# A change to a kernel

A Trainium2 kernel in raw Bass for eight cores. Each change is traced through the code before it is run; then its result is given, and at the end why.

## The inputs

The reference program's inputs, by name, type and shape, before any split over the cores:

~~~text
x: float32 [64, 64, 256]
ctx_1024: float32 [64, 64, 128]
fside_BxSx2_0: float32 [64, 64, 2]
L0_attn_Wq: float32 [256, 256]
L0_attn_bq: float32 [256]
L0_attn_Wk: float32 [256, 256]
L0_attn_bk: float32 [256]
L0_attn_Wv: float32 [256, 256]
L0_attn_bv: float32 [256]
L0_attn_Wo: float32 [256, 256]
L0_attn_bo: float32 [256]
L0_xattn_Wq: float32 [256, 256]
L0_xattn_Wkv: float32 [128, 512]
L0_xattn_Wout: float32 [256, 256]
L0_xattn_bout: float32 [256]
L0_ffn_w_gate: float32 [1024, 256]
L0_ffn_w_up: float32 [1024, 256]
L0_ffn_w_down: float32 [256, 1024]
~~~

## The kernel

This version passes the check below. Parts that the changes do not touch are left out, as marked.

~~~python
from contextlib import ExitStack
import concourse.bass as bass
from concourse import mybir
F32 = mybir.dt.float32
F32R = mybir.dt.float32r
F16 = mybir.dt.float16
BF16 = mybir.dt.bfloat16
ALU = mybir.AluOpType
ACT = mybir.ActivationFunctionType
AX_X = mybir.AxisListType.X
P = 128
NCORES = 8
SEQ = 64
NSEQ = 64 // NCORES
E = 256
CTX = 128
HID = 1024
TOK = 256
NT = NSEQ * SEQ // TOK
BPT = TOK // SEQ
NP = TOK // P
NG = 8
EC = E // P
ROWS = E // NG
VW = 64
LN_EPS = 1e-5
M_CLAMP = 60000.0
TWO_PI = (6.28125, 0.0019350051879882812, 3.0199159819149963e-07)
INV_TWO_PI = 0.15915494309189535
ROUND = 12582912.0
PI_IN = 3.1415925
HALF_PI = 1.5707963267948966
HPJ = 2
JOBS = HID // P // HPJ
ANGLES = NT * TOK * 8 // P
PACK = {"bqk": 2 * EC, "s_heads": 2, "x_heads": 4, "mask_q": SEQ, "mask_k": SEQ, "ident": P}
ROPE = {"rope_cols": 2, "pos": ANGLES}
def waits_alone(eng):
    eng.nop(nofuse=True)
class Weights:
    def __init__(self, nc, ctx, name, raw, loaded, parts=None, scale={}):
        self.nc, self.raw, self.loaded, self.scale = nc, raw, loaded, scale
        self.hi, self.lo = {}, {}
        for n, w in raw.items():
            if parts is None:
                self.hi[n], self.lo[n] = (ctx.enter_context(nc.sbuf_tensor(f"{name}_{n}_{part}", list(w.shape), F32R))[:]
# ... lines 47 to 51 left out
        self.hi_done = ctx.enter_context(nc.semaphore(f"{name}_high"))
        self.lo_done = {n: ctx.enter_context(nc.semaphore(f"{name}_{n}_low")) for n in raw}
    def __getitem__(self, n):
        return self.hi[n], self.lo[n]
    def split_high(self, act, n, p=0):
        k = self.pieces[n][p]
        act.wait_ge(self.loaded[n], 16)
        self.nc.scalar.activation(self.hi[n][:, k], self.raw[n][:, k], ACT.Copy,
                                  scale=self.scale.get(n, 1.0)).then_inc(self.hi_done, 1)
    def split_low(self, eng, unit, n, p=0):
        k = self.pieces[n][p]
        names = list(self.pieces)
        before = sum(len(self.pieces[m]) for m in names[:names.index(n)])
        eng.wait_ge(self.hi_done, before + p + 1)
        lo, raw, hi = self.lo[n][:, k], self.raw[n][:, k], self.hi[n][:, k].bitcast(F32)
        if n in self.scale:
            unit.scalar_tensor_tensor(lo, raw, self.scale[n], hi, ALU.mult, ALU.subtract).then_inc(self.lo_done[n], 1)
        else:
            unit.tensor_tensor(lo, raw, hi, ALU.subtract).then_inc(self.lo_done[n], 1)
    def wait(self, eng, *names):
        for n in names:
            eng.wait_ge(self.lo_done[n], len(self.pieces[n]))
class Norm:
    def __init__(self, sem):
        self.y = sem("residual_added")
        self.var = sem("variance_step")
        self.rstd = sem("rstd_done")
        self.new = sem("normed")
# ... lines 80 to 84 left out
        self.SPLIT = 3 * ROWS
        self.ROWS_M = self.SPLIT + const_rows
        self.ROWS_X = self.ROWS_M + 1
        self.NX = heads * SEQ // 512
        self.STEPS = NP * self.NX
# ... lines 90 to 95 left out
        self.vproj = sem("v_projected")
# ... lines 97 to 99 left out
        self.kr = [sem(f"k_rows_loaded{t}") for t in range(NT)]
        self.const_rows = sem("const_rows_loaded")
        self.spread = [sem(f"q_spread_{n}") for n in ("act", "dve")]
        self.mscore = sem("max_scores")
        self.mx = sem("maxima")
# ... lines 105 to 113 left out
        self.ahi = sem("attn_high")
# ... lines 115 to 125 left out
            self.rot = sem("rotated")
    def spreads(self, who):
        return (range(self.G - 3), range(max(0, self.G - 3), self.G))[who]
def decoder_layer(nc, a, out):
    with ExitStack() as ctx:
        build(nc, ctx, a, out)
def build(nc, ctx, a, out):
    def sb(name, shape, dt):
        return ctx.enter_context(nc.sbuf_tensor(name, shape, dt))
    def ps(name):
        return ctx.enter_context(nc.psum_tensor(name, [P, 512], F32))
    def sem(name):
        return ctx.enter_context(nc.semaphore(name))
    S = Attention(lambda n: sem(f"s_{n}"), 16, 6, False)
    C = Attention(lambda n: sem(f"x_{n}"), 32, 0, True)
    F = Norm(lambda n: sem(f"f_{n}"))
    Q3 = [sb(f"q3_{t}", [P, 4096], F32) for t in range(NT)]
    PT = [sb(f"probs{r}", [P, 2048], F32) for r in range(NP)]
    K3 = {L: sb(f"{n}_k3", [P, NT, 1024], F32) for L, n in ((S, "s"), (C, "x"))}
# ... lines 145 to 153 left out
    mx = [sb(f"maxima{t}", [P, C.MCOL], F32) for t in range(NT)]
    mT = [sb(f"maxima_t{t}", [C.MCOL, P], F16) for t in range(NT)]
    rec = sb("sums_inv", [P, NP, C.heads // 2, 2], F32)
    On = sb("attn", [P, NP, 2, P], F32)
    aT = [sb(f"attn_t_{part}", [P, NP, 2, P], F32R) for part in ("hi", "lo")]
    stats = sb("stats", [P, NT, NP, 6], F32)
    mv = sb("mean_var", [P, NT, NP, 2], F32)
    rstd = sb("rstd", [P, NT, NP], F32)
    minus_half = sb("minus_half", [P, 1], F32)
    ident_bf = sb("ident_bf", [P, P], BF16)
    mask_q, mask_k = (sb(n, [P, 512], BF16) for n in ("mask_q", "mask_k"))
    biases = sb("biases", [P, 3, E], F32)
    bv_bc, s_bo, x_bo = (biases[:, i] for i in range(3))
    angle = sb("angles", [P, 4, ANGLES], F32)
    pack = sb("small_inputs", [P, sum(PACK.values())], F32)
    rope_pack = sb("rope_inputs", [P, sum(ROPE.values())], F32)
    part = {}
    for buf, widths in ((pack, PACK), (rope_pack, ROPE)):
        at = 0
        for n, width in widths.items():
            part[n] = buf[:, at:at + width]
            at += width
# ... lines 176 to 185 left out
    def chunks(w, k):
        return w.rearrange("p (k n) -> p k n", k=k)
    def cut(buf, at, k, n):
        return buf[:, at:at + k * n].rearrange("p (k n) -> p k n", k=k)
# ... lines 190 to 196 left out
    cw = Weights(nc, ctx, "x", {"wk": cut(late[0], 512, 1, E), "wv": cut(late[0], 768, 1, E),
                                "wq": cut(late[1], 0, EC, E), "wo": cut(late[1], 512, EC, E)},
                 {"wk": s_late[0], "wv": s_late[0], "wq": s_late[1], "wo": s_late[1]})
    fw = Weights(nc, ctx, "f", {"wg": cut(Q3[0], 2048, EC, HID), "wu": cut(Q3[1], 2048, EC, HID),
                                **{f"wd{i}": cut(late[i], 0, HID // P // 2, E) for i in range(2)}}, s_fw)
    W = {S: sw, C: cw}
    psJ = [ps(f"chain{t}") for t in range(NT)]
    psX = [ps(f"scores{i}") for i in range(2)]
    psM = [ps(f"max_scores{i}") for i in range(2)]
    psO = [ps(f"pv{r}") for r in range(NP)]
    s_x = [sem(f"x_loaded{t}") for t in range(NT)]
    s_ctx = sem("ctx_loaded")
    s_tok = sem("tok_loaded")
    s_pack = sem("small_inputs_loaded")
    s_const = sem("biases_loaded")
    s_table = sem("cos_sin_stored")
    s_cs = sem("cos_sin_loaded")
    s_set = sem("minus_half_set")
    s_vset = sem("value_buffers_set")
    s_rope = sem("rope_inputs_loaded")
    s_mask = sem("masks_cast")
    s_first = sem("first_activations")
    s_chi, s_clo = sem("ctx_high"), sem("ctx_low")
    s_angle = sem("angle_step")
    s_sines = sem("cos_sin_made")
# ... lines 222 to 225 left out
    s_store = sem("out_stored")
    def q3(L, t):
        n = NG * BPT * L.G * SEQ
        return Q3[t][:].bitcast(F16)[0:L.ROWS_X, 0:n].rearrange("p (g b q) -> p g b q", g=NG, b=BPT)
    def k3(L, t):
        return K3[L][:, t].bitcast(F16)[0:L.ROWS_X, :].rearrange("p (g n) -> p g n", g=NG)
    def vb(L, t):
        return Vb[t][:, 0:NP * (L.heads * L.VS + VW)].rearrange("p (r n) -> p r n", r=NP)
    def values(L, t, b):
        return vb(L, t)[b * SEQ:(b + 1) * SEQ, :, 0:L.heads * L.VS].rearrange("p r (h w) -> p r h w", w=L.VS)[
            :, :, :, b * (L.d + 1):(b + 1) * (L.d + 1)]
    def po(L, pr):
        return psO[pr][:, 0:L.OW * L.heads // 2].rearrange("p (h w) -> p h w", w=L.OW)[:, :, 0:L.VS].rearrange(
            "p h (b e) -> p h b e", e=L.d + 1)
    def j2(bank):
        return bank[:].rearrange("p (c n) -> p c n", c=2)
    def attn_ps(t, pr):
        return psJ[t][:, bass.ts(pr, 2 * P)].rearrange("p (b r q) -> p b r q", b=2, r=2)
    def before(L, t):
        return (L, t - 1) if t else (S, NT - 1) if L is C else None
# ... lines 246 to 249 left out
    def wait_spread(eng, L, t):
        for who in range(2):
            eng.wait_ge(L.spread[who], (t + 1) * len(L.spreads(who)))
            waits_alone(eng)
    def gate_bank(n):
        return (psM, psX)[n % 2]
    def max_banks(t):
        return psM if t else psM + psX
    def last_product(L, t, pr):
        if L is F and t == NT - 1 and pr:
            return psO[pr][:, 0:E]
        return psJ[t][:, bass.ts(pr, E)]
    block = ctx.enter_context(nc.Block())
    def shift_row(eng, L, t):
        eng.wait_ge(L.mt, t + 1)
        waits_alone(eng)
        eng.dma_start(q3(L, t)[L.ROWS_M:L.ROWS_X], mT[t][0:L.MCOL]).then_inc(L.mrow[t], 16)
    @block.sync
    def _(sp):
        def move_rows(L, t, o):
            for part, done in enumerate((L.hi[o], L.lo[o])):
                sp.wait_ge(done, EC * (t + 1) if L is S else t + 1)
                waits_alone(sp)
                sp.dma_start(scratch[L][t, o, part].rearrange("r g n -> g r n"),
                             part16[o][t][:, part].rearrange("p c n -> p (c n)")).then_inc(L.scr[o][t], 16)
        def load_rows(L, t, o):
            sp.wait_ge(L.scr[o][t], 32)
            waits_alone(sp)
            both, high = (scratch[L][t, o, 0:n].rearrange("a r g n -> (a r) (g n)") for n in (2, 1))
            if o:
                to, done = k3(L, t), L.kr[t]
                sp.dma_start(to[0:ROWS].rearrange("p g n -> p (g n)"), high).then_inc(done, 16)
                sp.dma_start(to[ROWS:3 * ROWS].rearrange("p g n -> p (g n)"), both).then_inc(done, 16)
            else:
                if L is C:
                    wait_spread(sp, S, t)
                to, done = Qr[t][:].rearrange("p g n -> p (g n)"), L.qr[t]
                sp.dma_start(to[0:2 * ROWS], both).then_inc(done, 16)
                sp.dma_start(to[2 * ROWS:3 * ROWS], high).then_inc(done, 16)
        def store(t):
            for pr in range(NP):
                sp.wait_ge(F.new, NP * t + pr + 1)
                waits_alone(sp)
                sp.dma_start(x_out[t][:, pr], res[t][:, pr]).then_inc(s_store, 16)
        def load_late(i):
            sp.dma_start(late[i], a["late_w"][i]).then_inc(s_late[i], 16)
        def load_ffn(n):
            sp.dma_start(fw.raw[n], chunks(a[f"f_{n}"], EC)).then_inc(s_fw[n], 16)
        def load_ffn_down(i):
            if i:
                cw.wait(sp, "wq", "wo")
            else:
                sw.wait(sp, "wo")
                cw.wait(sp, "wk", "wv")
            waits_alone(sp)
            n = HID // P // 2
            sp.dma_start(fw.raw[f"wd{i}"], chunks(a["f_wd"], HID // P)[:, i * n:(i + 1) * n]).then_inc(s_fw[f"wd{i}"], 16)
        def load_x(t):
            sp.dma_start(x_raw[t], chunks(a["x_T"][t], EC)).then_inc(s_x[t], 16)
        load_x(0)
        sp.dma_start(s_raw["wq"], chunks(a["s_wq"], EC)).then_inc(s_w["wq"], 16)
        sp.dma_start(pack[:], a["small"]).then_inc(s_pack, 16)
        sp.dma_start(s_raw["wk"], chunks(a["s_wk"], EC)).then_inc(s_w["wk"], 16)
        load_x(1)
        sp.dma_start(s_raw["wv"], chunks(a["s_wv"], EC)).then_inc(s_w["wv"], 16)
        sp.dma_start(biases[:], a["biases"]).then_inc(s_const, 16)
        sp.dma_start(K3[C][:, :, 0:TOK], a["ctx_T"].rearrange("p (t n) -> p t n", t=NT)).then_inc(s_ctx, 16)
        load_late(0)
        move_rows(S, 0, 0)
        move_rows(S, 0, 1)
        load_rows(S, 0, 0)
        move_rows(S, 1, 0)
        load_rows(S, 0, 1)
        move_rows(S, 1, 1)
        load_rows(S, 1, 0)
        load_rows(S, 1, 1)
        sp.dma_start(stream[:].rearrange("p t r e -> p (t r) e"), chunks(a["x_tok"], NT * NP))\
            .then_inc(s_tok, 16)
        sp.wait_ge(S.mt, 1)
        waits_alone(sp)
        load_late(1)
        load_ffn("wg")
        load_ffn("wu")
        move_rows(C, 0, 1)
        shift_row(sp, S, 1)
        load_rows(C, 0, 1)
        move_rows(C, 1, 1)
        load_rows(C, 1, 1)
        for i in range(2):
            load_ffn_down(i)
        for t in range(NT):
            move_rows(C, t, 0)
            load_rows(C, t, 0)
        shift_row(sp, C, 1)
# ... lines 344 to 347 left out
    def _(pool):
        def store_angles():
            pool.wait_ge(s_sines, 2)
            waits_alone(pool)
            for k in range(2):
                pool.dma_start(table[:, k].rearrange("r (b n) -> b r n", n=ANGLES),
                             angle[:, 2 + k]).then_inc(s_table, 16)
        def load_angles():
            pool.wait_ge(s_table, 32)
            waits_alone(pool)
            pool.dma_start(cs[:].rearrange("p k n -> p (k n)"), table.rearrange("(o c) k n -> o c (k n)", o=1)
                         .to_broadcast([P // 8, 8, 2 * NT * TOK])).then_inc(s_cs, 16)
        def zero_values(L, t):
            if L is C:
                pool.wait_ge(S.pv, NP * (t + 1))
            nc.gpsimd.memset(vb(L, t), 0.0).then_inc(s_vset, 1)
            n = (NT * (L is C) + t) * 3
            pool.wait_ge(s_vset, n + 1)
            for b in range(2):
                nc.gpsimd.memset(values(L, t, b)[:, :, :, L.d:L.d + 1], 1.0).then_inc(s_vset, 1)
                pool.wait_ge(s_vset, n + 2 + b)
        def ctx_input(t):
            pool.wait_ge(s_ctx, 16)
            nc.gpsimd.tensor_copy(cx[t][0][:], ctx_raw[t]).then_inc(s_chi, 1)
            pool.wait_ge(s_chi, t + 1)
            nc.gpsimd.tensor_tensor(cx[t][1][:], ctx_raw[t], cx[t][0][:].bitcast(F32), ALU.subtract).then_inc(s_clo, 1)
        def by_cos(u):
            pool.wait_ge(C.plain, u + 1)
            if u == 0:
                pool.wait_ge(s_cs, 16)
            if u:
                pool.wait_ge(C.rot, u)
            nc.gpsimd.tensor_tensor(rot[:, 2].rearrange("p (c n) -> p c n", c=EC),
                                    rot[:, 0].rearrange("p (c n) -> p c n", c=EC),
                                    cs[:, 0:1, bass.ts(u % NT, TOK)].to_broadcast([P, EC, TOK]),
                                    ALU.mult).then_inc(C.cos, 1)
        def out_bias(L, t):
            if L is S:
                pool.wait_ge(s_tok, 16)
            else:
                pool.wait_ge(C.xtr, t + 1)
            bias = (s_bo if L is S else x_bo).rearrange("p (o n) -> p o n", o=1)
            nc.gpsimd.tensor_tensor(res[t], res[t], bias.to_broadcast([P, NP, E]), ALU.add).then_inc(L.xb, 1)
        def inverse_deviation(L, t, pr):
            pool.wait_ge(L.var, 3 * (NP * t + pr + 1))
            waits_alone(pool)
            nc.gpsimd.tensor_tensor(rstd[:, t, pr:pr + 1], rstd[:, t, pr:pr + 1], minus_half[:],
                                    ALU.pow).then_inc(L.rstd, 1)
        def hidden_low(t, j):
            n = JOBS * t + j
            pool.wait_ge(f_hhi, n + 1)
            nc.gpsimd.tensor_tensor(h_parts[j][1], hid[n % 2].rearrange("p (h n) -> p h n", h=HPJ),
                                    h_parts[j][0].bitcast(F32), ALU.subtract).then_inc(f_hlo, 1)
        nc.gpsimd.memset(minus_half[:], -0.5).then_inc(s_set, 1)
        pool.wait_ge(s_set, 1)
        for t in range(NT):
            zero_values(S, t)
        pool.dma_start(K3[S][S.SPLIT:S.ROWS_X].bitcast(F16), a["s_k_rows"].to_broadcast([7, NT, NG * TOK]))\
            .then_inc(S.const_rows, 16)
        pool.dma_start(q3(S, 0)[S.SPLIT:S.ROWS_M], a["q_rows"]).then_inc(S.const_rows, 16)
        store_angles()
        load_angles()
        for t in range(NT):
            ctx_input(t)
        cw.split_low(pool, nc.gpsimd, "wk")
        pool.wait_ge(S.vproj, NT)
        waits_alone(pool)
        pool.dma_start(q3(S, 1)[S.SPLIT:S.ROWS_M], a["q_rows"]).then_inc(S.const_rows, 16)
        pool.wait_ge(s_clo, NT)
        waits_alone(pool)
        pool.dma_start(K3[C][C.SPLIT:C.ROWS_X].bitcast(F16), a["x_k_rows"].to_broadcast([1, NT, NG * TOK]))\
            .then_inc(C.const_rows, 16)
        by_cos(0)
        cw.split_low(pool, nc.gpsimd, "wv")
        sw.split_low(pool, nc.gpsimd, "wo")
        by_cos(1)
        pool.wait_ge(s_const, 16)
        out_bias(S, 0)
        out_bias(S, 1)
        fw.split_low(pool, nc.gpsimd, "wg", 0)
        fw.split_low(pool, nc.gpsimd, "wg", 1)
        zero_values(C, 0)
        inverse_deviation(S, 0, 0)
        inverse_deviation(S, 0, 1)
        zero_values(C, 1)
        inverse_deviation(S, 1, 0)
        by_cos(2)
        inverse_deviation(S, 1, 1)
        by_cos(3)
        fw.split_low(pool, nc.gpsimd, "wd0")
        fw.split_low(pool, nc.gpsimd, "wd1")
        out_bias(C, 0)
        out_bias(C, 1)
        inverse_deviation(C, 0, 0)
# ... lines 442 to 456 left out
    def _(act):
        def high(t, o):
            act.wait_ge(S.qkproj[o], t + 1)
            bank = (psJ, psM)[o][t]
            for ch in range(EC):
                nc.scalar.activation(part16[o][t][:, 0, ch], bank[:, bass.ts(ch, TOK)], ACT.Identity,
                                     bias=bqk[:, o, ch:ch + 1]).then_inc(S.hi[o], 1)
        def plain(u):
            o, t = 1 - u // NT, u % NT
            act.wait_ge(C.qkproj[o], t + 1)
            if u:
                act.wait_ge(C.swap, u)
                act.wait_ge(C.cos, u)
            bank = (psJ, psO)[o][t]
            nc.scalar.activation(rot[:, 0], bank[:], ACT.Copy, scale=1.0 if o else C.d ** -0.5).then_inc(C.plain, 1)
        def rot_high(u):
            o, t = 1 - u // NT, u % NT
            act.wait_ge(C.rot, u + 1)
            act.wait_ge(S.scr[o][t], 32)
            nc.scalar.activation(part16[o][t][:, 0].rearrange("p c n -> p (c n)"), rot[:, 1],
                                 ACT.Copy).then_inc(C.hi[o], 1)
        def spread_q(L, t):
            act.wait_ge(L.qr[t], 32)
            if L is C:
                act.wait_ge(S.xscore, S.STEPS * (t + 1))
                fw.wait(act, ("wg", "wu")[t])
            for h in L.spreads(0):
                nc.scalar.activation(q3(L, t)[0:L.SPLIT, :, :, bass.ts(h, SEQ)].rearrange("r g b q -> r (g b) q"),
                                     Qr[t][:].rearrange("r g (b q) -> r (g b) q", q=SEQ), ACT.Copy,
                                     scale=head_rows[L][:, h:h + 1]).then_inc(L.spread[0], 1)
        def probs(L, t, k):
            pr, x = divmod(k, L.NX)
            act.wait_ge(L.xscore, t * L.STEPS + k + 1)
            prev = before(L, t)
            if prev:
                act.wait_ge(prev[0].pv, NP * prev[1] + pr + 1)
            if L is C and t == 0 and x == L.NX // 2:
                fw.wait(act, f"wd{pr}")
            nc.scalar.activation(PT[pr][:, bass.ts(x, 512)], psX[k % 2][:], ACT.Exp).then_inc(L.exp, 1)
        def attn_high(L, t, pr):
            act.wait_ge(L.atr, NP * t + pr + 1)
            prev = before(L, t)
            if prev:
                act.wait_ge(prev[0].proj, NP * prev[1] + pr + 1)
            nc.scalar.activation(aT[0][:, pr].rearrange("p r (b q) -> p b r q", b=2), attn_ps(t, pr),
                                 ACT.Copy).then_inc(L.ahi, 1)
        def input_high(tr, done, t):
            act.wait_ge(tr, t + 1)
            nc.scalar.activation(xs[t][0][:], j2(psJ[t]), ACT.Copy).then_inc(done, 1)
        def place_v(t):
            act.wait_ge(C.vproj, t + 1)
            act.wait_ge(s_vset, 3 * (NT + t + 1))
            for b in range(2):
                rows = slice(b * SEQ, (b + 1) * SEQ)
                nc.scalar.activation(values(C, t, b)[:, :, :, 0:C.d],
                                     psM[t][rows, :].rearrange("p (r h e) -> p r h e", r=NP, e=C.d),
                                     ACT.Copy).then_inc(C.vb, 1)
        def gate_tanh(t, j):
            n = JOBS * t + j
            act.wait_ge(f_gate, n + 1)
            if n == 0:
                act.wait_ge(S.xscore, NT * S.STEPS)
            if n > 1:
                act.wait_ge(f_act, n - 1)
            nc.scalar.activation(th[n % 2], gate_bank(n)[0][:], ACT.Tanh, scale=0.5).then_inc(f_tanh, 1)
        def hidden_high(t, j):
            n = JOBS * t + j
            act.wait_ge(f_hid, n + 1)
            if t:
                act.wait_ge(f_down, NP * (n - JOBS + 1))
            elif j == 0:
                act.wait_ge(S.proj, NP * NT)
            nc.scalar.activation(h_parts[j][0], hid[n % 2].rearrange("p (h n) -> p h n", h=HPJ),
                                 ACT.Copy).then_inc(f_hhi, 1)
# ... lines 531 to 533 left out
        act.wait_ge(s_angle, 9)
        nc.scalar.activation(angle[:, 3], angle[:, 0], ACT.Sin, scale=rope_cols[:, 1:2]).then_inc(s_sines, 1)
        nc.scalar.activation(angle[:, 2], angle[:, 2], ACT.Sin).then_inc(s_sines, 1)
        nc.scalar.activation(first_act[:, 1:2], minus_half[:], ACT.Exp).then_inc(s_first, 1)
        act.wait_ge(s_pack, 16)
        high(0, 0)
        high(0, 1)
        high(1, 0)
        high(1, 1)
        cw.split_high(act, "wk")
        cw.split_high(act, "wv")
        sw.split_high(act, "wo")
        plain(0)
        shift_row(act, S, 0)
        plain(1)
        probs(S, 0, 0)
        probs(S, 0, 1)
        rot_high(0)
        probs(S, 0, 2)
        probs(S, 0, 3)
        fw.split_high(act, "wg", 0)
        attn_high(S, 0, 0)
        fw.split_high(act, "wg", 1)
        rot_high(1)
        probs(S, 1, 0)
        probs(S, 1, 1)
        attn_high(S, 0, 1)
        for n in ("wq", "wo"):
            cw.split_high(act, n)
        probs(S, 1, 2)
        probs(S, 1, 3)
        attn_high(S, 1, 0)
        fw.split_high(act, "wu", 0)
        input_high(C.xtr, C.xhi, 0)
        attn_high(S, 1, 1)
        fw.split_high(act, "wu", 1)
        plain(2)
        place_v(0)
        rot_high(2)
        input_high(C.xtr, C.xhi, 1)
        plain(3)
        place_v(1)
# ... lines 576 to 602 left out
    def _(dve):
        def low(t, o):
            dve.wait_ge(S.hi[o], EC * (t + 1))
            bank = (psJ, psM)[o][t]
            for ch in range(EC):
                nc.vector.scalar_tensor_tensor(part16[o][t][:, 1, ch], bank[:, bass.ts(ch, TOK)],
                                               bqk[:, o, ch:ch + 1], part16[o][t][:, 0, ch],
                                               ALU.add, ALU.subtract).then_inc(S.lo[o], 1)
        def swapped(u):
            dve.wait_ge(C.plain, u + 1)
            if u:
                dve.wait_ge(C.lo[1 - (u - 1) // NT], (u - 1) % NT + 1)
            waits_alone(dve)
            nc.vector.stream_shuffle(rot[:, 1], rot[:, 0], [n ^ 1 for n in range(32)]).then_inc(C.swap, 1)
        def by_sin(u):
            dve.wait_ge(C.swap, u + 1)
            if u == 0:
                dve.wait_ge(s_cs, 16)
            nc.vector.tensor_tensor(rot[:, 1].rearrange("p (c n) -> p c n", c=EC),
                                    rot[:, 1].rearrange("p (c n) -> p c n", c=EC),
                                    cs[:, 1:2, bass.ts(u % NT, TOK)].to_broadcast([P, EC, TOK]),
                                    ALU.mult).then_inc(C.sin, 1)
        def rotated(u):
            dve.wait_ge(C.sin, u + 1)
            dve.wait_ge(C.cos, u + 1)
            nc.vector.tensor_tensor(rot[:, 1], rot[:, 1], rot[:, 2], ALU.add).then_inc(C.rot, 1)
        def rot_low(u):
            o, t = 1 - u // NT, u % NT
            dve.wait_ge(C.hi[o], t + 1)
            nc.vector.tensor_tensor(part16[o][t][:, 1].rearrange("p c n -> p (c n)"), rot[:, 1],
                                    part16[o][t][:, 0].rearrange("p c n -> p (c n)"),
                                    ALU.subtract).then_inc(C.lo[o], 1)
        def place_v(t):
            dve.wait_ge(S.vproj, t + 1)
            if t == 0:
                dve.wait_ge(s_vset, 3 * NT)
            for b in range(2):
                rows = slice(b * SEQ, (b + 1) * SEQ)
                bias = bv_bc[rows].rearrange("p (r h e) -> p r h e", r=1, e=S.d)
                nc.vector.tensor_tensor(values(S, t, b)[:, :, :, 0:S.d],
                                        psX[t][rows, :].rearrange("p (r h e) -> p r h e", r=NP, e=S.d),
                                        bias.to_broadcast([SEQ, NP, S.heads, S.d]), ALU.add).then_inc(S.vb, 1)
        def spread_q(L, t):
            dve.wait_ge(L.qr[t], 32)
            if L is C:
                dve.wait_ge(S.xscore, S.STEPS * (t + 1))
                fw.wait(dve, ("wg", "wu")[t])
            for h in L.spreads(1):
                nc.vector.tensor_scalar(q3(L, t)[0:L.SPLIT, :, :, bass.ts(h, SEQ)].rearrange("r g b q -> r (g b) q"),
                                        Qr[t][:].rearrange("r g (b q) -> r (g b) q", q=SEQ),
                                        head_rows[L][:, h:h + 1], None, ALU.mult).then_inc(L.spread[1], 1)
        def maxima(L, t, m):
            dve.wait_ge(L.mscore, t * L.STEPS + m + 1)
            if m == 0 and L is C:
                dve.wait_ge(S.mtr, t + 1)
            nc.vector.tensor_reduce(mx[t][:, bass.ts(m, 8)], max_banks(t)[m % len(max_banks(t))][:].rearrange("p (c k) -> p c k", k=SEQ),
                                    AX_X, ALU.max).then_inc(L.mx, 1)
        def shifts(L, t):
            dve.wait_ge(L.mtr, t + 1)
            if L is C:
                dve.wait_ge(S.mrow[t], 16)
            nc.vector.tensor_scalar(mT[t][0:L.MCOL], psJ[t][0:L.MCOL, 0:P], M_CLAMP, -M_CLAMP,
                                    ALU.min, ALU.max).then_inc(L.mt, 1)
        def normalise(L, t, pr):
            n = NP * t + pr + 1
            dve.wait_ge(L.pv, n)
            o = po(L, pr)
            inv = rec[:, pr, 0:L.heads // 2]
            nc.vector.reciprocal(inv, o[:, :, :, L.d:L.d + 1].rearrange("p h b e -> p h (b e)")).then_inc(L.rec, 1)
            dve.wait_ge(L.rec, n)
            prev = before(L, t)
            if prev:
                dve.wait_ge(prev[0].atr, NP * prev[1] + pr + 1)
            nc.vector.tensor_tensor(
                On[:, pr].rearrange("p b (h e) -> p b h e", e=L.d),
                o[:, :, :, 0:L.d].rearrange("p h b e -> p b h e"),
                inv.rearrange("p h (b e) -> p b h e", e=1).to_broadcast([P, 2, L.heads // 2, L.d]),
                ALU.mult).then_inc(L.on, 1)
        def attn_low(L, t, pr):
            dve.wait_ge(L.ahi, NP * t + pr + 1)
            nc.vector.tensor_tensor(aT[1][:, pr].rearrange("p r (b q) -> p b r q", b=2), attn_ps(t, pr),
                                    aT[0][:, pr].bitcast(F32).rearrange("p r (b q) -> p b r q", b=2),
                                    ALU.subtract).then_inc(L.alo, 1)
        def add_residual(L, t, pr):
            if L is F:
                dve.wait_ge(f_down, NP * JOBS * (t + 1) - (NP - 1 - pr if t == NT - 1 else 0))
            else:
                dve.wait_ge(L.proj, NP * t + pr + 1)
                dve.wait_ge(L.xb, t + 1)
            nc.vector.tensor_tensor(res[t][:, pr], last_product(L, t, pr), res[t][:, pr], ALU.add).then_inc(L.y, 1)
        def pair_sums(L, t, pr):
            dve.wait_ge(L.y, NP * t + pr + 1)
            nc.vector.bn_stats(stats[:, t, pr], res[t][:, pr]).then_inc(L.var, 1)
        def variance(L, t, pr):
            dve.wait_ge(L.var, 3 * (NP * t + pr) + 1)
            waits_alone(dve)
            nc.vector.bn_aggr(mv[:, t, pr], stats[:, t, pr]).then_inc(L.var, 1)
        def plus_eps(L, t, pr):
            dve.wait_ge(L.var, 3 * (NP * t + pr) + 2)
            waits_alone(dve)
            nc.vector.tensor_scalar(rstd[:, t, pr:pr + 1], mv[:, t, pr, 1:2], LN_EPS, None, ALU.add).then_inc(L.var, 1)
        def statistics(L, t, pr):
            pair_sums(L, t, pr)
            variance(L, t, pr)
            plus_eps(L, t, pr)
        def residual(L, t, pr):
            add_residual(L, t, pr)
            statistics(L, t, pr)
        def normed(L, t, pr):
            dve.wait_ge(L.rstd, NP * t + pr + 1)
            waits_alone(dve)
            nc.vector.tensor_scalar(res[t][:, pr], res[t][:, pr], mv[:, t, pr, 0:1], rstd[:, t, pr:pr + 1],
                                    ALU.subtract, ALU.mult).then_inc(L.new, 1)
        def input_low(hi_done, done, t):
            dve.wait_ge(hi_done, t + 1)
            nc.vector.tensor_tensor(xs[t][1][:], j2(psJ[t]), xs[t][0][:].bitcast(F32), ALU.subtract).then_inc(done, 1)
        def gated(t, j):
            n = JOBS * t + j
            dve.wait_ge(f_tanh, n + 1)
            if n > 1:
                dve.wait_ge(f_hlo, n - 1)
            nc.vector.scalar_tensor_tensor(hid[n % 2], th[n % 2], 1.0, gate_bank(n)[0][:],
                                           ALU.add, ALU.mult).then_inc(f_act, 1)
        def hidden(t, j):
            n = JOBS * t + j
            dve.wait_ge(f_up, n + 1)
            dve.wait_ge(f_act, n + 1)
            nc.vector.scalar_tensor_tensor(hid[n % 2], hid[n % 2], 0.5, gate_bank(n)[1][:],
                                           ALU.mult, ALU.mult).then_inc(f_hid, 1)
        def last_hidden_low():
            dve.wait_ge(f_hhi, NT * JOBS)
            nc.vector.tensor_tensor(h_parts[JOBS - 1][1], hid[(NT * JOBS - 1) % 2].rearrange("p (h n) -> p h n", h=HPJ),
                                    h_parts[JOBS - 1][0].bitcast(F32), ALU.subtract).then_inc(f_hlo_last, 1)
# ... lines 736 to 753 left out
        low(0, 0)
        low(0, 1)
        for mask, raw in ((mask_q, "mask_q"), (mask_k, "mask_k")):
            nc.vector.tensor_copy(mask[:].rearrange("p (h n) -> p h n", n=SEQ),
                                  part[raw].rearrange("p (h n) -> p h n", h=1).to_broadcast([P, 512 // SEQ, SEQ]))\
                .then_inc(s_mask, 1)
        nc.vector.tensor_copy(ident_bf[:], ident).then_inc(s_mask, 1)
        low(1, 0)
        low(1, 1)
        dve.wait_ge(s_const, 16)
        place_v(0)
        spread_q(S, 0)
        place_v(1)
        for m in range(S.STEPS):
            maxima(S, 0, m)
        shifts(S, 0)
        spread_q(S, 1)
        swapped(0)
        by_sin(0)
        maxima(S, 1, 0)
        maxima(S, 1, 1)
        rotated(0)
        maxima(S, 1, 2)
        maxima(S, 1, 3)
        shifts(S, 1)
        rot_low(0)
        swapped(1)
        normalise(S, 0, 0)
        by_sin(1)
        attn_low(S, 0, 0)
        rotated(1)
        normalise(S, 0, 1)
        rot_low(1)
        residual(S, 0, 0)
        attn_low(S, 0, 1)
        normed(S, 0, 0)
        for n in ("wq", "wo"):
            cw.split_low(dve, nc.vector, n)
        normalise(S, 1, 0)
        residual(S, 0, 1)
        attn_low(S, 1, 0)
        normed(S, 0, 1)
        normalise(S, 1, 1)
        residual(S, 1, 0)
        input_low(C.xhi, C.xlo, 0)
        attn_low(S, 1, 1)
        normed(S, 1, 0)
        add_residual(S, 1, 1)
        swapped(2)
        pair_sums(S, 1, 1)
        by_sin(2)
# ... lines 805 to 883 left out
    def _(pe):
        def mm3(out, w_hi, w_lo, x_hi, x_lo, first, last, shared=False):
            nc.tensor.matmul(out, w_hi, x_hi, start=first, stop=False, skip_group_check=shared)
            nc.tensor.matmul(out, w_hi, x_lo, start=False, stop=False, skip_group_check=shared)
            return nc.tensor.matmul(out, w_lo, x_hi, start=False, stop=last, skip_group_check=shared)
        def project_raw(t, o):
            w = s_raw["wk" if o else "wq"]
            for ch in range(EC):
                for k in range(EC):
                    last = nc.tensor.matmul((psJ, psM)[o][t][:, bass.ts(ch, TOK)], w[:, k, bass.ts(ch, P)],
                                            x_raw[t][:, k], start=k == 0, stop=k == EC - 1)
            last.then_inc(S.qkproj[o], 1)
        def project_v_raw(t):
            for pr in range(NP):
                for k in range(EC):
                    last = nc.tensor.matmul(psX[t][:, bass.ts(pr, E)], x_raw[t][:, k, bass.ts(pr, P)],
                                            s_raw["wv"][:, k], start=k == 0, stop=k == EC - 1)
            last.then_inc(S.vproj, 1)
        def project(L, t, o):
            w = W[L]["wk" if o else "wq"]
            x_hi, x_lo = cx[t] if L is C and o else xs[t]
            n_k = w[0].shape[1]
            bank = (psJ, psO if L is C else psM)[o][t]
            for ch in range(EC):
                for k in range(n_k):
                    last = mm3(bank[:, bass.ts(ch, TOK)], w[0][:, k, bass.ts(ch, P)], w[1][:, k, bass.ts(ch, P)],
                               x_hi[:, k], x_lo[:, k], k == 0, k == n_k - 1)
            last.then_inc(L.qkproj[o], 1)
        def project_v(L, t):
            if L is C:
                pe.wait_ge(S.mx, S.STEPS * NT)
            w = W[L]["wv"]
            x_hi, x_lo = cx[t] if L is C else xs[t]
            n_k = w[0].shape[1]
            bank = (psM if L is C else psX)[t]
            for pr in range(NP):
                for k in range(n_k):
                    x = bass.ts(pr, P)
                    last = mm3(bank[:, bass.ts(pr, E)], x_hi[:, k, x], x_lo[:, k, x], w[0][:, k], w[1][:, k],
                               k == 0, k == n_k - 1)
            last.then_inc(L.vproj, 1)
        def max_scores(L, t, m):
            banks = max_banks(t)
            if m >= len(banks):
                pe.wait_ge(L.mx, t * L.STEPS + m - len(banks) + 1)
            elif t:
                pe.wait_ge(L.mx, L.STEPS)
            elif L is S and m < 2:
                pe.wait_ge(S.lo[1], EC * (m + 1))
            elif L is S:
                pe.wait_ge(S.vb, 2 * (m - 1))
            elif m < 2:
                pe.wait_ge(C.vb, 2 * (m + 1))
            else:
                pe.wait_ge(S.exp, S.STEPS * NT)
            if m == 0:
                wait_spread(pe, L, t)
                pe.wait_ge(L.kr[t], 32)
                if t == 0:
                    pe.wait_ge(L.const_rows, 48 if L is S else 16)
            q, k, bank = q3(L, t), k3(L, t), banks[m % len(banks)]
            if L is S:
                nc.tensor.matmul(bank[:], ident_bf[:], mask_q[:], start=True, stop=True, skip_group_check=True)
            for i in range(8):
                g, b, h = (m * 8 + i) // (BPT * L.G // 2), (m * 8 + i) // (L.G // 2) % BPT, i % (L.G // 2)
                last = nc.tensor.matmul(bank[:, bass.ts(i, SEQ)], q[0:L.ROWS_M, g, b, bass.ts(h, P)],
                                        k[0:L.ROWS_M, g, i_chunk[b]], start=L is C and i == 0, stop=True,
                                        skip_group_check=True)
            last.then_inc(L.mscore, 1)
        def transpose_maxima(L, t):
            pe.wait_ge(L.mx, L.STEPS * (t + 1))
            waits_alone(pe)
            nc.tensor.transpose(psJ[t][0:L.MCOL, 0:P], mx[t][:, 0:L.MCOL], ident).then_inc(L.mtr, 1)
        def scores(L, t, k):
            pr, x = divmod(k, L.NX)
            if k > 1:
                pe.wait_ge(L.exp, t * L.STEPS + k - 1)
            elif t:
                pe.wait_ge(L.exp, L.STEPS)
            else:
                pe.wait_ge(L.mx, L.STEPS)
            if k == 0:
                pe.wait_ge(L.mrow[t], 16)
            q, keys, bank = q3(L, t), k3(L, t), psX[k % 2]
            if L is S:
                nc.tensor.matmul(bank[:], ident_bf[:], mask_k[:], start=True, stop=True, skip_group_check=True)
            n_g = 8 // L.G
            for b in range(2):
                for n in range(n_g):
                    g, b4 = x * n_g + n, 2 * pr + b
                    last = nc.tensor.matmul(bank[b * SEQ:(b + 1) * SEQ, bass.ts(n, L.G * SEQ)],
                                            keys[:, g, i_chunk[b4]], q[:, g, b4], start=L is C and n == 0, stop=True,
                                            skip_group_check=True)
            last.then_inc(L.xscore, 1)
        def attend(L, t, k):
            pr, x = divmod(k, L.NX)
            if x == 0:
                pe.wait_ge(L.vb, 2 * (t + 1))
                prev = before(L, t)
                if not prev:
                    pe.wait_ge(C.plain, pr + 1)
                else:
                    pe.wait_ge(prev[0].on, NP * prev[1] + pr + 1)
            pe.wait_ge(L.exp, t * L.STEPS + k + 1)
            for h in range(8 * x, 8 * x + 8):
                col = h // 2 * L.OW
                last = nc.tensor.matmul(psO[pr][(h % 2) * SEQ:(h % 2 + 1) * SEQ, col:col + VW],
                                        PT[pr][:, bass.ts(h, SEQ)], vb(L, t)[:, pr, h * L.VS:h * L.VS + VW],
                                        start=True, stop=True, skip_group_check=True)
            if x == L.NX - 1:
                last.then_inc(L.pv, 1)
        def transpose_attn(L, t, pr):
            pe.wait_ge(L.on, NP * t + pr + 1)
            if pr:
                pe.wait_ge(L.y, NP * t + pr)
            for b in range(2):
                last = nc.tensor.transpose(psJ[t][:, bass.ts(2 * pr + b, P)], On[:, pr, b], ident)
            last.then_inc(L.atr, 1)
        def project_out(L, t, pr):
            pe.wait_ge(L.alo, NP * t + pr + 1)
            wo = W[L]["wo"]
            for r in range(2):
                last = mm3(psJ[t][:, bass.ts(pr, E)], aT[0][:, pr, r], aT[1][:, pr, r], wo[0][:, r], wo[1][:, r],
                           r == 0, r == 1)
            last.then_inc(L.proj, 1)
        def transpose_input(L, done, t):
            pe.wait_ge(L.new, NP * (t + 1))
            for r in range(NP):
                for ch in range(EC):
                    last = nc.tensor.transpose(psJ[t][:, ch * TOK + r * P:ch * TOK + (r + 1) * P],
                                               res[t][:, r, bass.ts(ch, P)], ident)
            last.then_inc(done, 1)
        def gate_up(t, j):
# ... lines 1017 to 1019 left out
            if n == 0:
                pe.wait_ge(C.mx, C.STEPS * NT)
            banks = gate_bank(n)
            for which, (w, done) in enumerate(((fw["wg"], f_gate), (fw["wu"], f_up))):
                if n > 1:
                    pe.wait_ge((f_act, f_hid)[which], n - 1)
                elif n:
                    pe.wait_ge(C.exp, C.STEPS * NT)
                for h in range(HPJ):
                    for k in range(EC):
# ... lines 1030 to 1052 left out
        project_raw(0, 0)
        pe.wait_ge(s_w["wk"], 16)
        project_raw(0, 1)
        pe.wait_ge(s_x[1], 16)
        project_raw(1, 0)
        project_raw(1, 1)
        pe.wait_ge(s_w["wv"], 16)
        project_v_raw(0)
        project_v_raw(1)
        cw.wait(pe, "wk")
        for t in range(NT):
            pe.wait_ge(s_clo, t + 1)
            project(C, t, 1)
        pe.wait_ge(s_mask, 3)
        for m in range(S.STEPS):
            max_scores(S, 0, m)
        transpose_maxima(S, 0)
        max_scores(S, 1, 0)
        max_scores(S, 1, 1)
        scores(S, 0, 0)
        scores(S, 0, 1)
        attend(S, 0, 0)
        max_scores(S, 1, 2)
        scores(S, 0, 2)
        max_scores(S, 1, 3)
        attend(S, 0, 1)
        scores(S, 0, 3)
        transpose_maxima(S, 1)
        sw.wait(pe, "wo")
        attend(S, 0, 2)
        transpose_attn(S, 0, 0)
        attend(S, 0, 3)
        scores(S, 1, 0)
        project_out(S, 0, 0)
        scores(S, 1, 1)
        attend(S, 1, 0)
        transpose_attn(S, 0, 1)
        attend(S, 1, 1)
        project_out(S, 0, 1)
        scores(S, 1, 2)
        scores(S, 1, 3)
        cw.wait(pe, "wv")
        project_v(C, 0)
        transpose_attn(S, 1, 0)
# ... lines 1097 to 1101 left out
        transpose_attn(S, 1, 1)
        cw.wait(pe, "wq", "wo")
        pe.wait_ge(C.xlo, 1)
        project(C, 0, 0)
# ... lines 1106 to 1137 left out
        project_out(C, 1, 0)
        fw.wait(pe, *fw.raw)
        for j in range(JOBS):
            gate_up(0, j)
# ... lines 1142 to 1156 left out
def layout(inputs, core):
    import numpy as np
    g = {k: np.asarray(v) for k, v in inputs.items()}
    copy = np.ascontiguousarray
    def rows(b):
        return copy(np.broadcast_to(b, (P, b.shape[0])))
    def out_weights(w, d):
        return copy(w.reshape(E // d // 2, 2, d, E).transpose(1, 0, 2, 3).reshape(E, E))
    def split16(v):
        hi = v.astype(np.float16)
        return hi, (v - hi.astype(np.float64)).astype(np.float16)
    def grouped(w):
        lead = w.shape[:-1]
        return copy(np.moveaxis(w.reshape(*lead, NG // EC, EC, ROWS), -2, -3).reshape(*lead, E))
    def head_rows(d):
        rows_of = np.arange(P) % ROWS // d
        return copy((rows_of[:, None] == np.arange(ROWS // d)).astype(np.float32))
    def by_partition(w):
        return copy(w.reshape(-1, P, w.shape[1]).transpose(1, 0, 2).reshape(P, -1))
    mine = slice(core * NSEQ, (core + 1) * NSEQ)
    x = g["x"][mine].reshape(-1, E)
    pos = g["fside_BxSx2_0"][mine].reshape(-1, 2)
    a = {
        "x_tok": by_partition(x), "x_T": copy(np.stack([by_partition(x[t * TOK:(t + 1) * TOK].T) for t in range(NT)])),
        "ctx_T": copy(g["ctx_1024"][mine].reshape(-1, CTX).T),
        "s_wq": by_partition(grouped(g["L0_attn_Wq"].T)), "s_wk": by_partition(grouped(g["L0_attn_Wk"].T)),
        "s_wv": by_partition(g["L0_attn_Wv"].T),
        "biases": copy(np.stack([rows(g[n]) for n in ("L0_attn_bv", "L0_attn_bo", "L0_xattn_bout")], 1)),
        "f_wg": by_partition(g["L0_ffn_w_gate"].T), "f_wu": by_partition(g["L0_ffn_w_up"].T),
        "f_wd": by_partition(g["L0_ffn_w_down"].T),
    }
    wkv = g["L0_xattn_Wkv"]
    late = [[out_weights(copy(g["L0_attn_Wo"].T), 16), grouped(wkv[:, :E]), wkv[:, E:]],
            [grouped(g["L0_xattn_Wq"]), out_weights(g["L0_xattn_Wout"], 8)]]
    a["late_w"] = copy(np.stack([np.concatenate([w.reshape(-1, P, E).transpose(1, 0, 2).reshape(P, -1) for w in ws], 1)
                                 for ws in late]))
    freqs = (np.float32(10000.0) ** (-np.arange(2, dtype=np.float32) / np.float32(2))).astype(np.float32)
# ... lines 1194 to 1212 left out
    q_rows = np.zeros((6, NG, BPT, 2, SEQ), np.float16)
    q_rows[0:2, :, :, 0] = 1
    q_rows[2:4, :, :, 1] = 1
    q_rows[4] = -hi[:, :, :SEQ][:, None]
    q_rows[5] = -lo[:, :, :SEQ][:, None]
# ... lines 1218 to 1220 left out
def kernel(**inputs):
# ... lines 1222 to 1225 left out
    args = {n: nc.dram_tensor(f"in_{n}", v.shape, mybir.dt.from_np(v.dtype), kind="ExternalInput").ap()
            for n, v in per_core[0].items()}
    for n in "sx":
        args[f"{n}_scratch"] = nc.dram_tensor(f"{n}_split_parts", [NT, 2, 2, ROWS, NG // EC, EC * TOK], F16,
                                              kind="Internal").ap()
    args["table"] = nc.dram_tensor("cos_sin_table", [8, 2, NT * TOK], F32, kind="Internal").ap()
    out = nc.dram_tensor("out", [NSEQ * SEQ, E], F32, kind="ExternalOutput").ap()
# ... lines 1233 to 1237 left out
~~~

## The check

Each version is built for the chip and then run in the instruction-level simulator with its race detector on. The run must end, and the outputs must be finite and agree with the reference within bounds. A version can fail by a data race, a semaphore race, a deadlock, NaN or inf, wrong values, a read of memory that it has not written, or a refusal by the build. The simulator fills memory that was never written with NaN and refuses most reads of bytes that still belong to an earlier tile. The race detector takes semaphore waits and drains, with what follows from them, as order. Queue order serves between TensorE's matmuls and transposes, except in the row-tile case below; on another engine it does not order a compute instruction's write after an earlier compute instruction's read, whatever the distance. It also counts as data races, when nothing orders them, two engines on one PSUM bank and 32-partition quadrant, reads included; two matmuls from different row tiles of one tiling mode into one bank and quadrant; and two Pool instructions in which different Q7 cores both read or both write the same 16 partitions, the cores being counted from each operand's start partition. A wait on an engine's compute instruction covers its earlier compute instructions. Most reads of SBUF or PSUM bytes last written under another tensor's name are refused, padding included.

## Change 1, to the kernel above

~~~diff
--- before.py
+++ after.py
@@ -162,8 +162,10 @@
     minus_half = sb("minus_half", [P, 1], F32)
     ident_bf = sb("ident_bf", [P, P], BF16)
     mask_q, mask_k = (sb(n, [P, 512], BF16) for n in ("mask_q", "mask_k"))
-    biases = sb("biases", [P, 3, E], F32)
-    bv_bc, s_bo, x_bo = (biases[:, i] for i in range(3))
+    value_bias = sb("value_bias", [P, E], F32)
+    bv_bc = value_bias[:]
+    biases = sb("biases", [P, 2, E], F32)
+    s_bo, x_bo = (biases[:, i] for i in range(2))
     angle = sb("angles", [P, 4, ANGLES], F32)
     pack = sb("small_inputs", [P, sum(PACK.values())], F32)
     rope_pack = sb("rope_inputs", [P, sum(ROPE.values())], F32)
@@ -209,6 +211,7 @@
     s_tok = sem("tok_loaded")
     s_pack = sem("small_inputs_loaded")
     s_const = sem("biases_loaded")
+    s_bv = sem("value_bias_loaded")
     s_table = sem("cos_sin_stored")
     s_cs = sem("cos_sin_loaded")
     s_set = sem("minus_half_set")
@@ -312,9 +315,7 @@
         sp.dma_start(s_raw["wk"], chunks(a["s_wk"], EC)).then_inc(s_w["wk"], 16)
         load_x(1)
         sp.dma_start(s_raw["wv"], chunks(a["s_wv"], EC)).then_inc(s_w["wv"], 16)
-        sp.dma_start(biases[:], a["biases"]).then_inc(s_const, 16)
-        sp.dma_start(K3[C][:, :, 0:TOK], a["ctx_T"].rearrange("p (t n) -> p t n", t=NT)).then_inc(s_ctx, 16)
-        load_late(0)
+        sp.dma_start(value_bias[:], a["value_bias"]).then_inc(s_bv, 16)
         move_rows(S, 0, 0)
         move_rows(S, 0, 1)
         load_rows(S, 0, 0)
@@ -323,6 +324,11 @@
         move_rows(S, 1, 1)
         load_rows(S, 1, 0)
         load_rows(S, 1, 1)
+        sp.wait_ge(S.kr[0], 32)
+        waits_alone(sp)
+        sp.dma_start(K3[C][:, :, 0:TOK], a["ctx_T"].rearrange("p (t n) -> p t n", t=NT)).then_inc(s_ctx, 16)
+        load_late(0)
+        sp.dma_start(biases[:], a["biases"]).then_inc(s_const, 16)
         sp.dma_start(stream[:].rearrange("p t r e -> p (t r) e"), chunks(a["x_tok"], NT * NP))\
             .then_inc(s_tok, 16)
         sp.wait_ge(S.mt, 1)
@@ -330,8 +336,8 @@
         load_late(1)
         load_ffn("wg")
         load_ffn("wu")
+        shift_row(sp, S, 1)
         move_rows(C, 0, 1)
-        shift_row(sp, S, 1)
         load_rows(C, 0, 1)
         move_rows(C, 1, 1)
         load_rows(C, 1, 1)
@@ -406,29 +412,31 @@
             .then_inc(S.const_rows, 16)
         pool.dma_start(q3(S, 0)[S.SPLIT:S.ROWS_M], a["q_rows"]).then_inc(S.const_rows, 16)
         store_angles()
+        pool.wait_ge(S.vproj, NT)
+        waits_alone(pool)
+        pool.dma_start(q3(S, 1)[S.SPLIT:S.ROWS_M], a["q_rows"]).then_inc(S.const_rows, 16)
+        pool.wait_ge(S.kr[0], 32)
+        waits_alone(pool)
         load_angles()
         for t in range(NT):
             ctx_input(t)
         cw.split_low(pool, nc.gpsimd, "wk")
-        pool.wait_ge(S.vproj, NT)
-        waits_alone(pool)
-        pool.dma_start(q3(S, 1)[S.SPLIT:S.ROWS_M], a["q_rows"]).then_inc(S.const_rows, 16)
         pool.wait_ge(s_clo, NT)
         waits_alone(pool)
         pool.dma_start(K3[C][C.SPLIT:C.ROWS_X].bitcast(F16), a["x_k_rows"].to_broadcast([1, NT, NG * TOK]))\
             .then_inc(C.const_rows, 16)
-        by_cos(0)
         cw.split_low(pool, nc.gpsimd, "wv")
         sw.split_low(pool, nc.gpsimd, "wo")
-        by_cos(1)
         pool.wait_ge(s_const, 16)
         out_bias(S, 0)
         out_bias(S, 1)
+        by_cos(0)
         fw.split_low(pool, nc.gpsimd, "wg", 0)
         fw.split_low(pool, nc.gpsimd, "wg", 1)
         zero_values(C, 0)
         inverse_deviation(S, 0, 0)
         inverse_deviation(S, 0, 1)
+        by_cos(1)
         zero_values(C, 1)
         inverse_deviation(S, 1, 0)
         by_cos(2)
@@ -467,7 +475,7 @@
             if u:
                 act.wait_ge(C.swap, u)
                 act.wait_ge(C.cos, u)
-            bank = (psJ, psO)[o][t]
+            bank = (psJ, psM)[o][t]
             nc.scalar.activation(rot[:, 0], bank[:], ACT.Copy, scale=1.0 if o else C.d ** -0.5).then_inc(C.plain, 1)
         def rot_high(u):
             o, t = 1 - u // NT, u % NT
@@ -540,29 +548,29 @@
         high(0, 1)
         high(1, 0)
         high(1, 1)
+        shift_row(act, S, 0)
         cw.split_high(act, "wk")
         cw.split_high(act, "wv")
         sw.split_high(act, "wo")
-        plain(0)
-        shift_row(act, S, 0)
-        plain(1)
         probs(S, 0, 0)
         probs(S, 0, 1)
-        rot_high(0)
         probs(S, 0, 2)
         probs(S, 0, 3)
+        attn_high(S, 0, 0)
+        plain(0)
         fw.split_high(act, "wg", 0)
-        attn_high(S, 0, 0)
         fw.split_high(act, "wg", 1)
-        rot_high(1)
         probs(S, 1, 0)
         probs(S, 1, 1)
+        plain(1)
         attn_high(S, 0, 1)
+        rot_high(0)
         for n in ("wq", "wo"):
             cw.split_high(act, n)
         probs(S, 1, 2)
         probs(S, 1, 3)
         attn_high(S, 1, 0)
+        rot_high(1)
         fw.split_high(act, "wu", 0)
         input_high(C.xtr, C.xhi, 0)
         attn_high(S, 1, 1)
@@ -760,7 +768,7 @@
         nc.vector.tensor_copy(ident_bf[:], ident).then_inc(s_mask, 1)
         low(1, 0)
         low(1, 1)
-        dve.wait_ge(s_const, 16)
+        dve.wait_ge(s_bv, 16)
         place_v(0)
         spread_q(S, 0)
         place_v(1)
@@ -768,30 +776,30 @@
             maxima(S, 0, m)
         shifts(S, 0)
         spread_q(S, 1)
-        swapped(0)
-        by_sin(0)
         maxima(S, 1, 0)
         maxima(S, 1, 1)
-        rotated(0)
         maxima(S, 1, 2)
         maxima(S, 1, 3)
         shifts(S, 1)
-        rot_low(0)
-        swapped(1)
         normalise(S, 0, 0)
-        by_sin(1)
         attn_low(S, 0, 0)
-        rotated(1)
+        swapped(0)
         normalise(S, 0, 1)
-        rot_low(1)
+        by_sin(0)
         residual(S, 0, 0)
         attn_low(S, 0, 1)
         normed(S, 0, 0)
+        rotated(0)
+        rot_low(0)
         for n in ("wq", "wo"):
             cw.split_low(dve, nc.vector, n)
+        swapped(1)
         normalise(S, 1, 0)
         residual(S, 0, 1)
+        by_sin(1)
         attn_low(S, 1, 0)
+        rotated(1)
+        rot_low(1)
         normed(S, 0, 1)
         normalise(S, 1, 1)
         residual(S, 1, 0)
@@ -903,15 +911,16 @@
             w = W[L]["wk" if o else "wq"]
             x_hi, x_lo = cx[t] if L is C and o else xs[t]
             n_k = w[0].shape[1]
-            bank = (psJ, psO if L is C else psM)[o][t]
+            if o:
+                pe.wait_ge(S.mx, S.STEPS * NT)
+            bank = (psJ, psM)[o][t]
             for ch in range(EC):
                 for k in range(n_k):
                     last = mm3(bank[:, bass.ts(ch, TOK)], w[0][:, k, bass.ts(ch, P)], w[1][:, k, bass.ts(ch, P)],
                                x_hi[:, k], x_lo[:, k], k == 0, k == n_k - 1)
             last.then_inc(L.qkproj[o], 1)
         def project_v(L, t):
-            if L is C:
-                pe.wait_ge(S.mx, S.STEPS * NT)
+            pe.wait_ge(C.plain, t + 1)
             w = W[L]["wv"]
             x_hi, x_lo = cx[t] if L is C else xs[t]
             n_k = w[0].shape[1]
@@ -980,9 +989,7 @@
             if x == 0:
                 pe.wait_ge(L.vb, 2 * (t + 1))
                 prev = before(L, t)
-                if not prev:
-                    pe.wait_ge(C.plain, pr + 1)
-                else:
+                if prev:
                     pe.wait_ge(prev[0].on, NP * prev[1] + pr + 1)
             pe.wait_ge(L.exp, t * L.STEPS + k + 1)
             for h in range(8 * x, 8 * x + 8):
@@ -1059,10 +1066,6 @@
         pe.wait_ge(s_w["wv"], 16)
         project_v_raw(0)
         project_v_raw(1)
-        cw.wait(pe, "wk")
-        for t in range(NT):
-            pe.wait_ge(s_clo, t + 1)
-            project(C, t, 1)
         pe.wait_ge(s_mask, 3)
         for m in range(S.STEPS):
             max_scores(S, 0, m)
@@ -1082,6 +1085,10 @@
         attend(S, 0, 2)
         transpose_attn(S, 0, 0)
         attend(S, 0, 3)
+        cw.wait(pe, "wk")
+        for t in range(NT):
+            pe.wait_ge(s_clo, t + 1)
+            project(C, t, 1)
         scores(S, 1, 0)
         project_out(S, 0, 0)
         scores(S, 1, 1)
@@ -1181,7 +1188,8 @@
         "ctx_T": copy(g["ctx_1024"][mine].reshape(-1, CTX).T),
         "s_wq": by_partition(grouped(g["L0_attn_Wq"].T)), "s_wk": by_partition(grouped(g["L0_attn_Wk"].T)),
         "s_wv": by_partition(g["L0_attn_Wv"].T),
-        "biases": copy(np.stack([rows(g[n]) for n in ("L0_attn_bv", "L0_attn_bo", "L0_xattn_bout")], 1)),
+        "biases": copy(np.stack([rows(g[n]) for n in ("L0_attn_bo", "L0_xattn_bout")], 1)),
+        "value_bias": rows(g["L0_attn_bv"]),
         "f_wg": by_partition(g["L0_ffn_w_gate"].T), "f_wu": by_partition(g["L0_ffn_w_up"].T),
         "f_wd": by_partition(g["L0_ffn_w_down"].T),
     }
~~~

### Trace

1. Hunks in order.
- `biases` [P,3,E] becomes `value_bias` [P,E] plus `biases` [P,2,E]; `s_bv` is new.
- SP: the value bias loads early. `ctx_T`, `load_late(0)` and `biases` move behind a wait on `S.kr[0]`. `shift_row(sp, S, 1)` moves ahead of `move_rows(C, 0, 1)`.
- Pool: the `q_rows` DMA into q3(S,1) moves ahead of `load_angles`, with a wait on kr[0] between them. `by_cos(0)` and `by_cos(1)` move later.
- ACT: `plain` reads (psJ, psM). `shift_row` comes earlier; plain(0), plain(1), rot_high(0) and rot_high(1) come later.
- DVE: place_v waits on `s_bv`; the rotation steps for u=0,1 come later.
- PE: `project` with o=1 writes psM[t] after S.mx >= 8. `project_v` waits on C.plain. `attend` loses its C.plain wait. The two C key projections move behind attend(S,0,3).
- Host: `biases` has two planes and `value_bias` is added.

2. Bias bytes. 3·1024 B per partition becomes 1024 + 2048, with no growth. `rows(...)` gives [128,256], equal to `value_bias`; the stack of two gives [128,2,256]. `kernel` makes a DRAM tensor for every key in `per_core[0]`. `bv_bc` is read only by DVE place_v after `dve.wait_ge(s_bv, 16)`. `s_bo` and `x_bo` are read by Pool `out_bias` after `pool.wait_ge(s_const, 16)`. Each reader waits for its own DMA's full 16.

3. Does SP's new order lock? kr[0] reaches 32 through load_rows(S,0,1), which needs S.hi[1] and S.lo[1]; ACT `high` and DVE `low` need the raw projections. Neither engine waits on ctx, late weights or biases there. Next SP waits on S.mt 1: maxima(S,0,*) needs max_scores(S,0,*), whose const_rows wait is 48. Those three DMAs are K3[S], q3(S,0) and q3(S,1); behind `store_angles`, the third now waits only for S.vproj 2, from raw matmuls. This part is free of a cycle.

4. SP's shift_row(S,1) waits on S.mt 2: shifts(S,1) follows transpose_maxima(S,1), which needs S.mx 8. Could those depend on plain? DVE's maxima(S,1,0..3) now have no rotation step between them, and max_scores(S,1,2) needs mx 5, (1,3) mx 6. attend(S,0,0) needs S.vb 2 and S.exp 1; place_v(S) and probs(S,0,0) precede every rotation step. mrow[1] therefore arrives without C.plain, and scores(S,1,0) can go.

5. PE reaches the key projections after attend(S,0,3), exp 4. `cw.wait(pe, "wk")` needs Pool split_low, which needs ACT split_high, placed behind shift_row(act,S,0), S.mt 1: met. s_clo 1 and 2 come from ctx_input behind kr[0] 32: met. S.mx 8 was already met at transpose_maxima(S,1).

6. Bank psM. maxima(S,1,0..3) use psM[0], psM[1], psM[0], psM[1]. project(C,0,1) writes psM[0] after mx 8, so both last DVE reads are finished. plain(0) reads psM[0] after C.qkproj[1] 1; project(C,1,1) writes psM[1] meanwhile, another bank. project_v(C,0) overwrites psM[0]: the removed S.mx wait is covered by PE's earlier one, and plain(0)'s read by `pe.wait_ge(C.plain, t + 1)`. For t=1 the value is 2, after plain(1). No two engines share a bank here.

7. Bank psO. `attend` lost C.plain. Who read psO before attend(S,0,0)? Only the old plain(0), plain(1); both now read psM, and plain(2), plain(3) read psJ. For t=1, `prev[0].on` stays. Does normalise need bytes that the key projection used to fill? `po` reads 0:VS of each head slot, on both row halves; heads with h%2 = 0 and 1 write 64 columns from the same `h // 2 * L.OW`. All bytes read are written by attend.

8. The u=0 chain across engines. ACT: probs 0..3, attn_high(S,0,0), plain(0). attn_high needs atr 1, from normalise(S,0,0), ahead of swapped(0) on DVE. plain(0) needs qkproj 1, step 5. DVE swapped(0) needs plain 1; normalise(S,0,1) needs pv 2, attend(S,0,3), ahead of the projections; by_sin(0) needs s_cs; residual(S,0,0) needs proj 1 and xb 1. proj 1 needs alo 1, earlier on DVE; xb 1 is Pool out_bias ahead of by_cos(0). ACT plain(1) needs swap 1 and cos 1: by_cos(0) needs plain 1 only. attn_high(S,0,1) needs atr 2, from on 2 and y 1, both earlier on DVE than attn_low(S,0,1). It closes.

9. normed(S,0,0) needs rstd 1. Pool passes the wg halves (ACT splits behind plain(0)), zero_values(C,0) at pv 2, then var 3 from residual(S,0,0). rotated(0) needs cos 1, then rot_low(0) needs C.hi[1] 1: ACT rot_high(0) behind attn_high(S,0,1). The DVE splits of wq, wo need ACT splits placed after rot_high(0), which wait for late[1] only. Met.

10. The u=1 chain. swapped(1): plain 2, lo 1. normalise(S,1,0): pv 3, from attend(S,1,1), exp 6; probs(S,1,1) precedes plain(1). residual(S,0,1): proj 2, from alo 2. by_cos(1) sits behind inverse_deviation(S,0,1), var 6; DVE gives var 6 in residual(S,0,1), ahead of rotated(1). attn_low(S,1,0) needs ahi 3, atr 3: PE passes project_v(C,0) on plain 1, then on 3. ACT rot_high(1) follows attn_high(S,1,0) and needs rot 2, which DVE issues after attn_low(S,1,0). rot_low(1) then gets hi 2, and normed(S,0,1) gets rstd 2. PE lines 1097 to 1101 are left out.

11. Buffer hazards in `rot`, since DVE and ACT queue order does not cover a write after a read. rot[:,0]: plain(1) waits swap 1 and cos 1, the two readers. rot[:,1]: swapped(1) waits lo[1] 1, which follows hi[1] 1, so both readers are done. rot[:,2]: by_cos(1) waits rot 1. rec[:,0]: normalise(S,1,0) waits pv 3, behind attend(S,1,0)'s on 1. part16[1][t]: rot_high waits scr 32. All are ordered by semaphores.

12. K3[C]: load_rows(C,t,1) overwrites the staged context. It follows C.scr, C.hi, qkproj and s_clo t+1, so ctx_input(t) has finished reading. The x_k_rows DMA keeps its s_clo 2 wait. Declarations of cs, cx, rot and late are left out.

13. Pool neighbours: by_cos(0) and by_cos(1) start at partition 0 and touch rot[:,2]; the b=1 memsets that start at partition 64 are waited out inside `zero_values`. No unordered pair in which different cores both read or both write the same 16 partitions arises here.

14. Weighing: no fault followed from any step. The riskiest new access is project_v(C,t) writing psM[t] over the keys that ACT reads; `pe.wait_ge(C.plain, t + 1)` closes it. The next risk is the long cross-engine order of steps 8 to 10, which closes in the printed lines. The forecast is a pass, with the remainder resting on left-out PE lines.

Verdict before the run: it passes the check (chance of passing: 84 in 100).

### Result

The version passed the check. It also gave the right result on a Trainium2 chip.

## Why change 1 passed

A near version deadlocked:

~~~text
DeadlockException: Deadlock detected!
simulate(): machine quiescent with 5 timeline(s) still parked — deadlock:
  Core 0: ACT waits for DVE, DVE waits for PE, PE waits for PL, PL waits for ACT.
  Core 0: ACT is stuck at I-341 (EventSemaphore, just before kernel.py:269): s_maxima_copied (Sem126) is 0 and must be >= 1. DVE I-610 (TensorScalarPtr, kernel.py:671) would add 1, but comes 9 instructions after I-601, where DVE is stuck; 1 more instruction would add to it.
[cut]
~~~

From that version to this one:

~~~diff
--- before.py
+++ after.py
@@ -413,12 +413,13 @@
         pool.dma_start(q3(S, 0)[S.SPLIT:S.ROWS_M], a["q_rows"]).then_inc(S.const_rows, 16)
         store_angles()
+        pool.wait_ge(S.vproj, NT)
+        waits_alone(pool)
+        pool.dma_start(q3(S, 1)[S.SPLIT:S.ROWS_M], a["q_rows"]).then_inc(S.const_rows, 16)
         pool.wait_ge(S.kr[0], 32)
+        waits_alone(pool)
         load_angles()
         for t in range(NT):
             ctx_input(t)
         cw.split_low(pool, nc.gpsimd, "wk")
-        pool.wait_ge(S.vproj, NT)
-        waits_alone(pool)
-        pool.dma_start(q3(S, 1)[S.SPLIT:S.ROWS_M], a["q_rows"]).then_inc(S.const_rows, 16)
         pool.wait_ge(s_clo, NT)
         waits_alone(pool)
@@ -561,14 +562,14 @@
         fw.split_high(act, "wg", 1)
         probs(S, 1, 0)
-        rot_high(0)
         probs(S, 1, 1)
         plain(1)
         attn_high(S, 0, 1)
+        rot_high(0)
         for n in ("wq", "wo"):
             cw.split_high(act, n)
         probs(S, 1, 2)
         probs(S, 1, 3)
+        attn_high(S, 1, 0)
         rot_high(1)
-        attn_high(S, 1, 0)
         fw.split_high(act, "wu", 0)
         input_high(C.xtr, C.xhi, 0)
~~~

The order easiest to break was Pool's. `max_scores(S, 0, 0)` needs `S.const_rows` at 48, so all three constant-row DMAs, the one into `q3(S, 1)` included. This change also puts `shift_row(act, S, 0)` ahead of `cw.split_high(act, "wk")`.

In the near version that third DMA sat behind `cw.split_low(pool, nc.gpsimd, "wk")`. Pool waits for ACT's split; ACT waits in `shift_row` for `S.mt` 1; DVE's `shifts(S, 0)` sits behind maxima of scores that PE does not issue before 48. The message prints this ring: ACT on DVE (`s_maxima_copied` 0, must be >= 1), DVE on PE, PE on Pool, Pool on ACT. That DVE I-601 belongs to the first `maxima` is likely.

Here the DMA stands before `pool.wait_ge(S.kr[0], 32)` and, behind `store_angles`, needs only `S.vproj` 2, from raw matmuls.

The ACT hunk removes two later rings. The near `rot_high(0)` needed `rotated(0)`, which DVE issues after `attn_low(S, 0, 1)`, whose `attn_high` stood behind `rot_high(0)`; `rot_high(1)` and `attn_high(S, 1, 0)` form the same ring. The near run stopped before either, so these two are not run.

The deciding rule comes from the code and the message: each queue blocks at its wait, and no ring of such waits may close.

The trace in hindsight. The forecast was right. Step 3 decided it: the third DMA behind 48 "now waits only for S.vproj 2". Step 5 then places the `wk` split behind `S.mt` 1, which can be met. Steps 9 and 10 put `rot_high(0)` and `rot_high(1)` behind the two `attn_high` calls that they need, which keeps the other two rings from closing. One statement in step 8 is false: `by_cos(0)` does not need plain 1 only, because it also waits for `s_cs` 16. Pool issues that DMA in `load_angles`, ahead of `by_cos(0)`, so no ring follows and the forecast stands. Step 14 ranks the `psM` overwrite first, though the cross-engine order was where the near version broke. Step 10 rests partly on left-out PE lines, step 7 on the left-out `L.OW`, and step 12 names left-out declarations. The pass settles, for the simulator, the doubt of step 14 about those PE lines.

To carry over. When a wait moves ahead of other work on one engine, list what each other engine still needs from the instructions now behind it, and check every part of a shared count such as 48, even the part for a later tile.
